# A change to a kernel

A Trainium2 kernel in raw Bass. Each change is traced through the code before it is run; then its result is given, and at the end why.

## The inputs

From the reference program:

~~~python
kernel_name = 'mk_adaln_d2_jaxref_r8_8c9f8e'
~~~

The reference program's inputs, by name, type and shape:

~~~text
L0_attn_x: float32 [8, 512, 128]
L0_attn_Wc_down: float32 [128, 64]
L0_attn_Wq_up: float32 [64, 128]
L0_attn_Wkv_up: float32 [64, 16]
L0_attn_Wc_proj: float32 [128, 128]
L0_ffn_Wr: float32 [128, 8]
L0_ffn_W1: float32 [8, 128, 512]
L0_ffn_b1: float32 [8, 512]
L0_ffn_W2: float32 [8, 512, 128]
L0_ffn_b2: float32 [8, 128]
L0_c: float32 [8, 128]
L0_wmod: float32 [128, 768]
L1_attn_W_qkv: float32 [128, 384]
L1_attn_ln_gamma: float32 [8]
L1_attn_ln_beta: float32 [8]
L1_attn_W_proj: float32 [128, 128]
L1_attn_b_proj: float32 [128]
L1_ffn_W_r: float32 [128, 128]
L1_ffn_W_k: float32 [128, 128]
L1_ffn_W_v: float32 [128, 128]
L1_ffn_mu_r: float32 [128]
L1_ffn_mu_k: float32 [128]
L1_c: float32 [8, 128]
L1_wmod: float32 [128, 768]
~~~

## The kernel

This version passes the check below. Parts that the changes do not touch are left out, as marked.

~~~python
from contextlib import ExitStack
import concourse.bass as bass
from concourse import mybir
F32 = mybir.dt.float32
BF16 = mybir.dt.bfloat16
I32 = mybir.dt.int32
ALU = mybir.AluOpType
ACT = mybir.ActivationFunctionType
AX_X = mybir.AxisListType.X
P = 128
NB, T, D = 8, 512, 128
NT = T // P
NTILE = NB * NT
NH, DH = 16, 8
LAT = 64
NE, DI = 8, 512
CAP = 1024
NC_DI = DI // P
NS = CAP // P
ROW = D + NE
# ... lines 21 to 87 left out
def program(nc, ctx, ins, out):
    def sb(name, shape, dt=F32):
        return ctx.enter_context(nc.sbuf_tensor(name, shape, dt))
    def sem(name):
        return ctx.enter_context(nc.semaphore(name))
# ... lines 93 to 98 left out
    def dram(name, shape, dt):
        return nc.dram_tensor(name, shape, dt, kind="Internal").ap()
    d_q = [dram(f"d_q{i}", [PARTS, DH, NH, T], BF16) for i in range(2)]
    d_k = [dram(f"d_k{i}", [PARTS, DH, T], BF16) for i in range(2)]
    d_m = [dram(f"d_m{i}", [PARTS, 64, P], BF16) for i in range(2)]
    d_y = [dram(f"d_y{i}", [NH, DH + 1, T], F32) for i in range(2)]
    d_r = [dram(f"d_r{i}", [NH, T], F32) for i in range(2)]
# ... lines 106 to 112 stand in the diff
    X = sb("X", [P, NTILE, D])
    ident = sb("ident", [P, P])
    identb = sb("identb", [P, P], BF16)
    maskT = sb("maskT", [P, P], BF16)
    neghalf = sb("neghalf", [P, NT])
# ... lines 118 to 120 left out
    zrow = sb("zrow", [P, D])
    biti = sb("biti", [P, DIGITS + 1, 3], I32)
    bitf = sb("bitf", [P, DIGITS])
    WT = sb("WT", [P, 3, D])
    GG = sb("GG", [P, NB, D])
    WPG = sb("WPG", [P, NB, D])
    WVG = sb("WVG", [P, NB, D])
    BPG = sb("BPG", [P, NB, D])
# ... lines 129 to 137 left out
    SC = sbm("SC", [P, NE, NTILE])
    w1 = sbm("w1", [P, NE, DI])
    w2 = sbm("w2", [P, NE, NC_DI, D])
    b1T = sbm("b1T", [P, NE, NC_DI])
# ... lines 142 to 151 left out
    w_r = sb0("w_r", [P, NE])
# ... lines 153 to 187 left out
    lge = sb0("lge", [P, NT, NE])
    lgx = sb0("lgx", [P, NT, NE])
    lgs = sb0("lgs", [P, NT])
    lgr = sb0("lgr", [P, NT])
    s_x = [sem("x_loaded0"), sem("x_loaded1"), sem("x_loaded_rest")]
    s_w, s_wqkv, s_wrest = sem("weights_loaded"), sem("qkv_weights_loaded"), sem("other_weights_loaded")
    s_eye, s_modT = sem("masks_ready"), sem("mod_columns_done")
    s_qz = sem("queries_cleared")
    s_lw = sem("late_weights_loaded")
    s_phase = sem("phase_done")
    s_downT, s_downT_cp, s_fold, s_fold_cp = (sem("w_down_transposed"), sem("w_down_copied"), sem("w_folded"),
                                              sem("w_fold_copied"))
    s_mod_e, s_silu, s_modps, s_modR = sem("mod_exp"), sem("silu_ready"), sem("mod_ps_full"), sem("mod_rows_done")
# ... lines 201 to 203 left out
    S = {n: sem("a0_" + n) for n in names}
    dnames = ["q_st0", "q_st1", "k_st0", "k_st1", "q_in0", "q_in1", "m_st", "m_in0", "m_in1", "y_st0", "y_st1",
              "yt_in", "lc_in", "r_st", "rl_in", "h_st", "tab_st", "cb_st", "cb_in0", "cb_in1"]
    DS = {n: sem("a0_" + n) for n in dnames}
    s_dve, s_pool = sem("dve_chain"), sem("pool_chain")
    tl_pe, tl_dve, tl_rs = sem("a0_last_pe"), sem("a0_last_dve"), sem("a0_last_rstd")
    tab7 = BPG[:, :, :].rearrange("p b d -> p (b d)")[:, 0:NT * ROW].rearrange("p (i f) -> p i f", f=ROW)
    SCh = WPG[:, 0:2, :].rearrange("p h (e x) -> p h e x", x=P // NE)
    hT7 = GG[:, 0:NT, :].rearrange("p i d -> p (i d)")
# ... lines 213 to 219 left out
    def per_head(name):
        return bass.AP(ins[name].tensor, 0, [[0, NH], [1, DH], [1, 1]])
    late_weights = [
        (w_qkv[:, :], ins["L1_attn_W_qkv"]), (w_proj[:, :], ins["L1_attn_W_proj"]),
        (b_proj[:, :], bass.AP(ins["L1_attn_b_proj"].tensor, 0, [[0, P], [1, D]])),
# ... lines 225 to 230 left out
    ] + [(w2[:, e, :, :], ins["L0_ffn_W2"][e].rearrange("(c p) d -> p c d", p=P)) for e in range(NE)]
    M0 = Misc(misc_order(), 1)
    chains = {}
    def link(eng, s, ins):
        chains[id(s)] = chains.get(id(s), 0) + 1
        ins.then_inc(s, 1)
        eng.wait_ge(s, chains[id(s)])
    def barrier(eng, k):
        eng.drain().then_inc(s_phase, 1)
        eng.wait_ge(s_phase, 5 * k)
    def bc(ap, shape):
        return ap.to_broadcast(shape)
    def tensor_part(pe):
# ... lines 244 to 267 left out
        def scores_T(b, s, half):
# ... lines 269 to 281 left out
            if i == g:
                for c in range(2):
                    part = ps_s[half][:, 512 * c:512 * c + 512].rearrange("p (h q) -> p h q", q=P)
                    eye = bc(identb[64 * c:64 * c + 64, 64 * c:64 * c + 64].unsqueeze(1), [64, 4, 64])
                    for turn in range(2):
                        o = 64 * (c ^ turn)
                        last = nc.tensor.matmul(part[:, :, o:o + 64], (maskT, maskX)[turn][64 * c:64 * c + 64, :], eye,
# ... lines 289 to 291 left out
        def values(t, part):
            b, s = divmod(t, NSTEP)
            g, i = STEPS[s]
            if part == 1:
# ... lines 296 to 305 left out
        def maxima(n, groups):
            for o, k in groups:
                b = n + o
                if not 0 <= b < NB:
                    continue
# ... lines 311 to 321 left out
                nc.tensor.matmul(diag, identb[:, :], bc(maskT[:, :].unsqueeze(1), [P, len(hs), P]),
                                 start=False, stop=True, skip_group_check=True).then_inc(S["mx_full"], 1)
        def misc(kind, b):
# ... lines 325 to 330 left out
            elif kind == "q":
                last = nc.tensor.matmul(m[:, :], w_fold[:, 0:D], hT[:, :], start=True, stop=True)
            elif kind == "k":
# ... lines 334 to 339 left out
            elif kind == "v":
# ... lines 341 to 343 left out
            elif kind == "m":
                pe.wait_ge(S["red_done"], NGRP * (b + 1))
                last = nc.tensor.transpose(m[0:64, 0:P], MX[b % 2][:, :], ident[:, :])
            elif kind == "pj":
# ... lines 348 to 352 left out
            elif kind == "h2":
# ... lines 354 to 356 left out
            elif kind == "lg":
                for i in range(NT):
                    last = nc.tensor.matmul(m[:, NE * i:NE * i + NE], h2T[:, P * i:P * i + P], w_r[:, :],
                                            start=True, stop=True)
            last.then_inc(S["misc_full"], 1)
        def last_rows_T(g, bank_):
# ... lines 363 to 365 left out
            elif g < NT - 1:
# ... lines 367 to 389 left out
        def last_logits(k, bank_, done):
            pe.wait_ge(tl_dve, done)
            for i in range(*TILES[k]):
                last = nc.tensor.matmul(bank_[:, NE * i:NE * i + NE], hT7[:, P * i:P * i + P], w_r[:, :],
# ... lines 394 to 428 left out
    def scalar_part(act):
# ... lines 430 to 460 left out
        def y_out(Y):
            b, g = divmod(Y, NT)
            act.wait_ge(S["pv_done"], NSTEP * b + STEPS.index((g, g)) + 1)
            if Y - 2 >= NT * LB:
                act.wait_ge(tl_pe, Y - 2 - NT * LB + 1)
            elif Y >= 2:
                act.wait_ge(DS[f"y_st{Y % 2}"], 64 * (Y // 2))
            nc.scalar.activation(ysb[Y % 2][:, :], ps_y[:, :], ACT.Copy).then_inc(S["y_ev"], 1)
# ... lines 469 to 494 left out
    def vector_part(dve):
        def lk(ins):
            link(dve, s_dve, ins)
# ... lines 498 to 546 left out
        def misc(kind, b):
# ... lines 548 to 575 left out
            elif kind == "pj":
                full((kind, b))
                nc.vector.tensor_tensor(X[:, NT * b:NT * b + NT, :], X[:, NT * b:NT * b + NT, :],
                                        m[:, :].rearrange("p (i d) -> p i d", i=NT), ALU.add).then_inc(S["misc_free"], 1)
# ... lines 580 to 613 left out
        def last_rows(g, bank_, done):
# ... lines 615 to 618 left out
            nc.vector.tensor_tensor(yrows[:, g, :].rearrange("p (j l d) -> p l j d", j=4, l=4), v4[:, :, :, 0:DH],
                                    bc(r4.unsqueeze(3), [P, 4, 4, DH]), ALU.mult).then_inc(tl_dve, 1)
# ... lines 621 to 624 left out
        def last_add(k, bank_, done):
            lo, hi = TILES[k]
            dve.wait_ge(tl_pe, done)
            lk(nc.vector.tensor_tensor(X[:, NT * LB + lo:NT * LB + hi, :], X[:, NT * LB + lo:NT * LB + hi, :],
                                       bank_[:, P * lo:P * hi].rearrange("p (i d) -> p i d", d=D), ALU.add))
            for i in range(lo, hi):
                last = nc.vector.bn_stats(stat2[:, i, :], X[:, NT * LB + i, :])
# ... lines 632 to 640 left out
        def last_logits(k, bank_, done):
            lo, hi = TILES[k]
            dve.wait_ge(tl_pe, done)
            lg = bank_[:, NE * lo:NE * hi].rearrange("p (i e) -> p i e", e=NE)
# ... lines 645 to 647 left out
            nc.vector.tensor_tensor(lge[:, lo:hi, :], lg, bc(lgm[:, lo:hi].unsqueeze(2), [P, hi - lo, NE]),
# ... lines 649 to 652 left out
        for n in range(-LEAD, NB + TAIL):
            for s in range(NSTEP):
# ... lines 655 to 668 left out
                if 0 <= b < NB and s == 0:
                    dve.wait_ge(s_x[min(b, 2)], 16 if b < 2 else 16 * (NB - 2))
                    norm_stats(X[:, NT * b:NT * b + NT, :], stat, mv[b % 2], S["mv_rdy"])
# ... lines 672 to 674 left out
                if 0 <= b < LB - 1 and s == 0:
# ... lines 676 to 678 left out
                    norm_stats(X[:, NT * b:NT * b + NT, :], stat2, mv2, S["mv2_rdy"])
# ... lines 680 to 694 left out
                if n == LB and s == 6:
# ... lines 696 to 698 left out
                    norm_stats(X[:, NT * b:NT * b + NT, :], stat2, mv2, S["mv2_rdy"])
# ... lines 700 to 734 left out
    def gpsimd_part(pool):
        def lk(ins):
            link(pool, s_pool, ins)
        lk(nc.gpsimd.memset(ident[:, :], 0.0))
        lk(nc.gpsimd.affine_select(out=ident[:, :], in_=ident[:, :], compare_op=ALU.not_equal, fill=1.0, base=0,
                                   pattern=[[-1, P]], channel_multiplier=1))
        lk(nc.gpsimd.memset(identb[:, :], 0.0))
        lk(nc.gpsimd.affine_select(out=identb[:, :], in_=identb[:, :], compare_op=ALU.not_equal, fill=1.0, base=0,
                                   pattern=[[-1, P]], channel_multiplier=1))
        lk(nc.gpsimd.memset(maskT[:, :], 0.0))
        lk(nc.gpsimd.affine_select(out=maskT[:, :], in_=maskT[:, :], compare_op=ALU.is_ge, fill=-BIG, base=0,
                                   pattern=[[-1, P]], channel_multiplier=1))
# ... lines 747 to 758 left out
        def router_tables():
# ... lines 760 to 772 left out
            NG = P // NE
            gv = group.rearrange("p (a b) -> p a b", b=NG)
            lk(nc.gpsimd.affine_select(out=gv, in_=gv, compare_op=ALU.is_ge, fill=0.0, base=0,
                                       pattern=[[-NG, NE], [0, NG]], channel_multiplier=1))
            lk(nc.gpsimd.affine_select(out=gv, in_=gv, compare_op=ALU.is_ge, fill=0.0, base=NG - 1,
                                       pattern=[[NG, NE], [0, NG]], channel_multiplier=-1))
        for n in range(-LEAD, NB + TAIL):
            for s in range(NSTEP):
                b = n + 2
                if 0 <= b < NB and s == 0:
                    pool.wait_ge(S["mv_rdy"], b + 1)
                    lk(nc.gpsimd.tensor_scalar(ve[:, :], mv[b % 2][:, :, 1], EPS, None, ALU.add))
# ... lines 785 to 787 left out
                    norm_apply(xn, X[:, NT * b:NT * b + NT, :], mv[b % 2], rs[b % 2], S["xn_rdy"])
# ... lines 789 to 803 left out
                if 0 <= b < LB - 1 and s == 0:
                    pool.wait_ge(S["mv2_rdy"], b + 1)
                    lk(nc.gpsimd.tensor_scalar(ve2[:, :], mv2[:, :, 1], EPS, None, ALU.add))
# ... lines 807 to 809 left out
                    norm_apply(xn2, X[:, NT * b:NT * b + NT, :], mv2, rs2, S["xn2_rdy"])
                if 0 <= b < LB - 1 and s == 3:
# ... lines 812 to 817 left out
                    lk(nc.gpsimd.tensor_tensor(h, xn2[:, :, :], bc(cb[b % 2][:, 2:3, :], [P, NT, D]), ALU.mult))
                    nc.gpsimd.tensor_tensor(h, h, bc(cb[b % 2][:, 1:2, :], [P, NT, D]),
                                            ALU.add).then_inc(S["h2_rdy"], 1)
# ... lines 821 to 829 left out
        def last_rstd(lo, hi):
            lk(nc.gpsimd.tensor_scalar(ve2[:, lo:hi], mv2[:, lo:hi, 1], EPS, None, ALU.add))
# ... lines 832 to 838 left out
    def sync_part(sp):
# ... lines 840 to 842 left out
        sp.dma_start(X[:, 0:NT, :], xv[0]).then_inc(s_x[0], 16)
# ... lines 844 to 847 left out
        for b in range(1, NB):
            sp.dma_start(X[:, NT * b:NT * b + NT, :], xv[b]).then_inc(s_x[min(b, 2)], 16)
        def y_store(Y):
            b, g = divmod(Y, NT)
            sp.wait_ge(S["y_ev"], Y + 1)
# ... lines 853 to 855 left out
            for j in range(4):
                sp.dma_start(d_y[b % 2][4 * j:4 * j + 4, :, P * g:P * g + P].rearrange("h d q -> d h q"),
                             ysb[Y % 2][32 * j:32 * j + DH + 1, :].rearrange("p (h q) -> p h q", q=P)
                             ).then_inc(DS[f"y_st{Y % 2}"], 16)
        for n in range(-LEAD, NB + TAIL):
            for s in range(NSTEP):
# ... lines 862 to 868 left out
                if 0 <= b < LB and s == 0:
# ... lines 870 to 875 left out
                    sp.dma_start(lc[:, :], bass.AP(y.tensor, DH * T, [[(DH + 1) * T, NH], [64, T // 64], [1, 64]])
                                 ).then_inc(DS["lc_in"], 16)
                    sp.dma_start(yt[:, :], bass.AP(y.tensor, 0, [[(DH + 1) * T, NH], [T, DH], [1, T]])
                                 ).then_inc(DS["yt_in"], 16)
                if 0 <= b < LB and s == 4:
# ... lines 881 to 886 left out
                    sp.dma_start(rl[:, :], bass.AP(r.tensor, 0, [[T, NH], [0, DH], [1, T]])).then_inc(DS["rl_in"], 16)
# ... lines 888 to 890 left out
                if 0 <= n < NB and s == 5:
# ... lines 892 to 895 left out
                    sp.dma_start(cb[n % 2][:, :, :].rearrange("p a d -> p (a d)"),
                                 bass.AP(d_cb.tensor, 3 * D * n, [[0, P], [1, 3 * D]])).then_inc(DS[f"cb_in{n % 2}"], 16)
                b = n + 2
                if 0 <= b < NB and s == 4:
# ... lines 900 to 903 left out
                    for i in range(NT):
                        sp.dma_start(bass.AP(d_k[par].tensor, P * i, [[T, DH], [DH * T, PARTS], [1, P]]),
                                     ks[32 * i:32 * i + DH, :, :]).then_inc(DS[f"k_st{par}"], 16)
                if 0 <= b < NB and s == 5:
                    par = b % 2
                    sp.wait_ge(DS[f"k_st{par}"], 64 * (b // 2 + 1))
                    for c in range(PARTS):
                        sp.dma_start(K[b % QB][24 * c:24 * c + 24, :],
                                     bass.AP(d_k[par].tensor, c * DH * T, [[0, PARTS], [T, DH], [1, T]])
# ... lines 913 to 916 left out
                    for a in range(PARTS):
                        sp.dma_start(bass.AP(d_q[par].tensor, a * D * T, [[T, NH], [NH * T, DH], [1, T]]),
                                     qs[:, a, :]).then_inc(DS[f"q_st{par}"], 16)
                    sp.wait_ge(DS[f"q_st{par}"], 48 * (b // 2 + 1))
                    for c in range(PARTS):
                        sp.dma_start(Q[b % QB][24 * c:24 * c + 24].rearrange("r h q -> r (h q)"),
                                     bass.AP(d_q[par].tensor, 0, [[NH * T, PARTS * DH], [1, NH * T]])
                                     ).then_inc(DS[f"q_in{par}"], 16)
                b = n + 1
                if 0 <= b < NB and s == 7:
# ... lines 927 to 932 left out
                    for a in range(PARTS):
                        sp.dma_start(Q[b % QB][KR + a:KR + a + 1, :, :],
                                     bass.AP(d_m[par].tensor, a * 64 * P, [[P, NH], [NH * P, NT], [1, P]])
                                     ).then_inc(DS[f"m_in{par}"], 16)
                if (s == 7 and 0 <= n - 2 < LB - 2) or (n, s) in ((LB, 4), (NB, 0)):
                    b = n - 2
                    sp.wait_ge(S["misc_free"], M0.full(("h2", b)))
                    sp.dma_start(d_hT[:, T * b:T * b + T], h2T[:, :]).then_inc(DS["h_st"], 16)
# ... lines 941 to 949 stand in the diff
                    sp.dma_start(d_tab[T * b:T * b + T, :].rearrange("(i p) f -> p i f", p=P),
                                 tab[:, :, :]).then_inc(DS["tab_st"], 16)
        sp.wait_ge(tl_dve, 14)
        sp.dma_start(d_hT[:, T * LB:T * NB], hT7).then_inc(DS["h_st"], 16)
        sp.wait_ge(tl_dve, 16)
# ... lines 955 to 961 stand in the diff
    g.X = X
    g.ident = ident
    g.identb = identb
    g.neghalf = neghalf
# ... lines 966 to 977 left out
    g.gamma = gamma
    g.beta = beta
    g.computed = sem("experts_computed")
    g.s_dve, g.s_pool = s_dve, s_pool
# ... lines 982 to 988 stand in the diff
    g.WT, g.GG, g.WPG, g.WVG, g.BPG, g.m1, g.gmean = WT, GG, WPG, WVG, BPG, m1, gmean
    stages = [(tensor_part, scalar_part, vector_part, gpsimd_part, sync_part), moe(nc, ctx, g)]
    mid.close()
    stages.append(block1(nc, ctx, g, out))
# ... lines 993 to 1013 left out
def moe(nc, ctx, g):
# ... lines 1015 to 1017 left out
    def sem(name):
        return ctx.enter_context(nc.semaphore(name))
    def bc(ap, shape):
        return ap.to_broadcast(shape)
    NG = P // NE
    NR = NE - 1
    ITS = (0, 0, 0, 1, 2, 3, 4, 5, 6, 7, 0)
    CHUNK_OF = {it: c for c, it in enumerate(it for it, e in enumerate(ITS) if e == 0)}
    IT_OF = [ITS.index(rx + 1) for rx in range(NR)]
    LOOP = 3
    AHEAD = 2
    GATE = 2 * NS
# ... lines 1030 to 1044 left out
    TH = sb("TH", [P, NE])
    gt = sb("gt", [P, NE, NTILE])
    eq = sb("eq", [P, NE, NTILE])
    sel = sb("sel", [P, NE, NTILE])
    run = sb("run", [P, NE, NTILE])
    pos = sb("pos", [P, NE, NTILE])
    onesv = sb("onesv", [P, NE, NTILE])
    need = sb("need", [P, NE])
    posi = sb("posi", [P, NE, NTILE], I32)
    slot = sb("slot", [P, NE, NTILE], I32)
    stile = sb("stile", [P, NE, NTILE], I32)
    kval = sb("kval", [P, NS])
    ohA = sb("ohA", [P, NTILE, NS])
    slotf = sb("slotf", [P, NE, NTILE])
    A = sb("A", [P, NE, NTILE, 2 * NS], BF16)
    R = [sb(f"R{i}", [P, NTILE, P], BF16) for i in range(2)]
    lst = sb("lst", [P, 2 * NS])
    lstf = sb("lstf", [P, NS])
    idx = sb("idx", [P, NE, NS], I32)
    b2T = sb("b2T", [P, NE])
    OT = [sb(f"OT{i}", [P, 512]) for i in range(2)]
    XG = [sb(f"XG{i}", [P, NS, ROW]) for i in range(4)]
    XT = [sb(f"XT{i}", [P, CAP]) for i in range(2)]
    H = [sb(f"H{i}", [P, NC_DI, 512]) for i in range(2)]
    Y = [sb(f"Y{i}", [P, NS, D]) for i in range(2)]
    XD = [y[:, :, :].rearrange("p k d -> p (k d)") for y in Y] + [sb(f"XD{i}", [P, CAP])[:, :] for i in range(2)]
    YD = sb("YD", [P, NTILE * P])
    gbT = sb("gbT", [P, NB])
    b2g = sb("b2g", [P, NB])
    gate0 = sb("gate0", [P, NTILE])
    g.AC = [sb(f"AC{i}", [P, T // P, D]) for i in range(2)]
# ... lines 1076 to 1083 left out
    ps_r = ph.enter_context(nc.psum_tensor("ps_r", [P, 512], F32))
    consts, r_ps, r_sel = sem("r_consts"), sem("r_products"), sem("r_selections")
    rnd, cnt_rdy, sum_rdy = sem("r_round_chain"), sem("r_counts"), sem("r_sums")
    b2_in = sem("m_b2_loaded")
    SCORES_T, THRESHOLDS, ABOVE, EQUAL, IOTAS, RANKS = range(1, 7)
# ... lines 1089 to 1095 stand in the diff
    s_dve, s_pool = g.s_dve, g.s_pool
    d_in = [sem(f"m_rows_loaded{c}") for c in range(4)]
    gb_ps, gb_cp, b2g_rdy = sem("m_gate_column_ps"), sem("m_gate_column"), sem("m_b2_gated")
    wT_ps, wT_cp, gg_ps, gg_cp = sem("p_wT_ps"), sem("p_wT"), sem("p_gates_ps"), sem("p_gates")
    def link(eng, s, ins):
        g.chains[id(s)] = g.chains.get(id(s), 0) + 1
        ins.then_inc(s, 1)
        eng.wait_ge(s, g.chains[id(s)])
    def gpsimd_part(pool):
        def lk(ins):
            link(pool, s_pool, ins)
        pool.wait_ge(b2_in, 16)
        pool.wait_ge(gb_cp, 1)
        nc.gpsimd.tensor_tensor(b2g[:, :], gbT[:, :], bc(b2T[:, 0:1], [P, NB]), ALU.mult).then_inc(b2g_rdy, 1)
        pool.wait_ge(g.tab_st, 16 * NB)
        def gathers(rx):
# ... lines 1112 to 1138 stand in the diff
    def vector_part(dve):
        def lk(ins):
            link(dve, s_dve, ins)
        V = nc.vector
        V.memset(ones[:, :], 1.0)
# ... lines 1144 to 1151 left out
        with dve.Fori(0, DIGITS // UNROLL) as q:
            for x in range(UNROLL):
                r = UNROLL * q + x
                for k in range(3):
                    last = V.tensor_scalar(hit[k][:, :], ST[:, :], cand[:, k:k + 1].bitcast(F32), None, ALU.is_ge,
                                           ALU.add, accum_out=cnt[:, k:k + 1])
                last.then_inc(cnt_rdy, 1)
                dve.wait_ge(rnd, 4 * r + 1)
                V.tensor_tensor(nxt[:, :], bc(thr[:, 0:1], [P, 3]),
                                biti[:, bass.ds(r + 1, 1), :].rearrange("p o k -> p (o k)"), ALU.bitwise_or)
                dve.wait_ge(sum_rdy, r + 1)
                V.tensor_scalar(took[:, :], ps_r[:, 0:3], float(CAP), None, ALU.is_ge, ALU.add,
                                accum_out=takef[:, 0:1]).then_inc(rnd, 1)
                dve.wait_ge(rnd, 4 * r + 2)
                V.tensor_tensor(take[:, :], takef[:, :], bitf[:, bass.ds(r, 1)], ALU.mult).then_inc(rnd, 1)
                dve.wait_ge(rnd, 4 * r + 3)
                V.tensor_tensor(cand[:, :], nxt[:, :], bc(take[:, 0:1], [P, 3]), ALU.bitwise_or).then_inc(rnd, 1)
# ... lines 1169 to 1171 left out
        V.tensor_copy(thb[:, :], bc(thr[:, :].bitcast(F32), [P, P])).then_inc(r_sel, 1)
        dve.wait_ge(r_ps, THRESHOLDS)
        lk(V.tensor_copy(TH[:, :], ps_r[:, P:2 * P].rearrange("p (e x) -> p e x", x=NG)[:, :, 0]))
        full3 = [P, NE, NTILE]
        V.tensor_tensor(gt[:, :, :], g.SC[:, :, :], bc(TH[:, :].unsqueeze(2), full3), ALU.is_gt).then_inc(r_sel, 1)
        V.tensor_tensor(eq[:, :, :], g.SC[:, :, :], bc(TH[:, :].unsqueeze(2), full3), ALU.is_equal).then_inc(r_sel, 1)
        dve.wait_ge(r_ps, ABOVE)
        lk(V.tensor_reduce(need[:, :], ps_r[:, 256:512].rearrange("p (e t) -> p e t", t=NTILE), AX_X, ALU.add))
        V.tensor_scalar(need[:, :], need[:, :], -1.0, float(CAP), ALU.mult, ALU.add).then_inc(r_sel, 1)
        dve.wait_ge(r_sel, NEEDED)
        def ranks(dst, ps):
            lk(V.tensor_tensor_scan(run[:, :, :].rearrange("p e t -> p (e t)"),
                                    onesv[:, :, :].rearrange("p e t -> p (e t)"), ps[:, 256:512], 0.0, ALU.mult, ALU.add))
            lk(V.tensor_tensor(dst[:, :, :], run[:, :, :], ps[:, 0:256].rearrange("p (e t) -> p e t", t=NTILE), ALU.add))
        dve.wait_ge(r_ps, EQUAL)
        ranks(pos, ps_l)
        lk(V.tensor_tensor(sel[:, :, :], pos[:, :, :], bc(need[:, :].unsqueeze(2), full3), ALU.is_lt))
        lk(V.tensor_tensor(sel[:, :, :], sel[:, :, :], eq[:, :, :], ALU.mult))
        V.tensor_tensor(sel[:, :, :], sel[:, :, :], gt[:, :, :], ALU.add).then_inc(r_sel, 1)
        dve.wait_ge(r_ps, IOTAS)
        V.tensor_copy(iota_p[:, :], ps_r[:, P:P + 1])
        lk(V.tensor_scalar(iota[:, :], ps_r[:, 0:P], -1.0, None, ALU.add))
        lk(V.tensor_scalar(kval[:, :], iota[:, 0:NS], float(P), None, ALU.mult))
# ... lines 1195 to 1198 left out
        lk(V.scalar_tensor_tensor(slotf[:, :, :], slot[:, :, :], 1.0, sel[:, :, :], ALU.add, ALU.mult))
        def tile_onehot(e):
            wide = [P, NTILE, NS]
            lk(V.tensor_tensor(ohA[:, :, :], bc(stile[:, e, :].unsqueeze(2), wide), bc(kval[:, :].unsqueeze(1), wide),
                               ALU.is_equal))
            V.tensor_tensor(A[:, e, :, 0:NS], ohA[:, :, :], bc(iota[:, 0:NTILE].unsqueeze(2), wide), ALU.mult)
            lk(V.tensor_scalar(A[:, e, :, NS:2 * NS], ohA[:, :, :], iota_p[:, 0:1], None, ALU.mult))
        def onehot(rx):
# ... lines 1207 to 1209 left out
            V.tensor_tensor(R[rx % 2][:, :, :], bc(ps_r[:, 0:P].unsqueeze(1), [P, NTILE, P]),
                            bc(slotf[:, rx + 1, :].unsqueeze(2), [P, NTILE, P]), ALU.is_equal).then_inc(R_rdy, 1)
        def index(rx):
            dve.wait_ge(l_ps, rx + 1)
            lk(V.tensor_copy(lst[:, :], ps_l[:, 0:2 * NS]))
            nc.vector.scalar_tensor_tensor(lstf[:, :], lst[:, 0:NS], float(P), lst[:, NS:2 * NS], ALU.mult,
                                           ALU.add).then_inc(l_free, 1)
            dve.wait_ge(l_free, rx + 1)
            V.tensor_copy(idx[:, rx + 1, :], lstf[:, :]).then_inc(idx_rdy, 1)
        for rx in range(AHEAD):
            onehot(rx)
            index(rx)
        V.tensor_tensor(gate0[:, :], sel[:, 0, :], g.SC[:, 0, :], ALU.mult)
        qk4 = g.w_qkv[:, 0:2 * D].rearrange("c (h d) -> c h d", d=DH)
        lk(V.tensor_reduce(g.gmean[:, :], qk4, AX_X, ALU.add))
        V.scalar_tensor_tensor(qk4, bc(g.gmean[:, :].unsqueeze(2), [P, 2 * NH, DH]), -1.0 / DH, qk4, ALU.mult, ALU.add)
# ... lines 1226 to 1237 stand in the diff
            if e:
                if rx + AHEAD < NR:
# ... lines 1240 to 1261 stand in the diff
        dve.wait_ge(g.computed, 3)
    def tensor_part(pe):
        T_ = nc.tensor
        for h in range(2):
            last = T_.transpose(ps_x[1][:, P * h:P * h + P], SCh[:, h, :, :].rearrange("p e t -> p (e t)"), g.ident[:, :])
# ... lines 1267 to 1269 left out
        def lists(rx):
# ... lines 1271 to 1277 left out
            for t in range(NTILE):
                last = T_.matmul(ps_l[:, 0:2 * NS], R[rx % 2][:, t, :], A[:, rx + 1, t, :], start=(t == 0), stop=(t == NTILE - 1))
# ... lines 1280 to 1287 left out
        def first(it, h, c):
            u = NC_DI * (2 * it + h) + c
            e = ITS[it]
            if c == 0 and e:
                pe.wait_ge(x_cp, 2 * (e - 1) + h + 1)
            elif c == 0 and h == 0:
                pe.wait_ge(d_in[CHUNK_OF[it]], 16)
            if u >= 2:
                pe.wait_ge(h_cp, u - 1)
            rows = XT[(e - 1) % 2] if e else XD[CHUNK_OF[it]]
            T_.matmul(ps_h[u % 2][:, :], g.w1[:, e, P * c:P * c + P], rows[:, 512 * h:512 * h + 512],
                      start=True, stop=True).then_inc(h_ps, 1)
# ... lines 1300 to 1311 stand in the diff
        def outputs_T(it, h):
            pe.wait_ge(o_cp, 2 * it + h + 1)
            for k in range(4):
# ... lines 1315 to 1322 stand in the diff
                o = CAP * c + 512 * h + P * k
                last = T_.transpose(ps_o[h][:, P * k:P * k + P], YD[:, o:o + P], g.ident[:, :])
            last.then_inc(oT_ps, 1)
        def dense(k):
# ... lines 1327 to 1334 left out
        def gates(b):
            pe.wait_ge(l_free, min(b + AHEAD + 1, NR))
# ... lines 1337 to 1368 left out
        lists(0)
        for k in range(38, 42):
            dense(k)
        lists(1)
# ... lines 1373 to 1378 stand in the diff
            e, j = ITS[it], it - LOOP
            for h in range(2):
                for c in range(NC_DI):
                    if ITS[it - 1] and e and h == 0 and c == 2:
                        outputs_T(it - 1, 1)
                    first(it, h, c)
            if e and e - 1 + AHEAD < NR:
                lists(e - 1 + AHEAD)
            if it + 1 < len(ITS) and ITS[it + 1]:
# ... lines 1388 to 1390 left out
            for h in range(2):
                for c in range(NC_DI):
                    second(it, h, c)
            if e:
# ... lines 1395 to 1403 stand in the diff
        pe.wait_ge(g.computed, 3)
    def scalar_part(act):
        act.wait_ge(gb_ps, 1)
        nc.scalar.activation(gbT[:, :], ps_l[:, 0:NB], ACT.Copy).then_inc(gb_cp, 1)
# ... lines 1408 to 1412 left out
        def gelu(it, h):
            if it >= 1:
                act.wait_ge(o_ps, 2 * it - 1 + h)
            for c in range(NC_DI):
                u = NC_DI * (2 * it + h) + c
                act.wait_ge(h_ps, u + 1)
                nc.scalar.activation(H[h][:, c, :], ps_h[u % 2][:, :], ACT.Gelu,
                                     bias=g.b1T[:, ITS[it], c:c + 1]).then_inc(h_cp, 1)
        def out_copy(it, h):
            e = ITS[it]
# ... lines 1423 to 1429 stand in the diff
                b = 2 * c + h
                nc.scalar.activation(YD[:, CAP * c + 512 * h:CAP * c + 512 * h + 512], ps_o[h][:, :], ACT.Identity,
                                     bias=b2g[:, b:b + 1], scale=gbT[:, b:b + 1]).then_inc(o_cp, 1)
        act.wait_ge(b2g_rdy, 1)
        for it in range(len(ITS)):
            for h in range(2):
                gelu(it, h)
            if it >= LOOP and it + 1 < len(ITS) and ITS[it + 1]:
                for h in range(2):
                    rows_copy(ITS[it], h)
            for h in range(2):
                out_copy(it, h)
            if it == LOOP - 1:
# ... lines 1443 to 1449 left out
    def sync_part(sp):
        sp.dma_start(b2T[:, :], g.ins["L0_ffn_b2"].rearrange("e d -> d e"), allow_slow_non_contiguous=True
                     ).then_inc(b2_in, 16)
        for c in range(len(CHUNK_OF)):
# ... lines 1454 to 1460 stand in the diff
    return tensor_part, scalar_part, vector_part, gpsimd_part, sync_part
LEAD1, TAIL1 = 3, 4
NU = 2 * NT
HU = NH // 2
DV = DH + 1
# ... lines 1466 to 1490 left out
def block1(nc, ctx, g, out):
# ... lines 1492 to 1494 left out
    def sem(name):
        return ctx.enter_context(nc.semaphore(name))
    def bc(ap, shape):
        return ap.to_broadcast(shape)
    X, modT, ident = g.X, g.modT, g.ident
    wqk = g.w_qkv[:, 0:2 * D]
    GG, WPG, WVG, BPG, WT, m1 = g.GG, g.WPG, g.WVG, g.BPG, g.WT, g.m1
    AC, stat = g.AC, g.bstat
# ... lines 1503 to 1546 left out
    S = {n: sem("b1_" + n) for n in names}
    k_in = [sem(f"b1_keys_in{i}") for i in range(2)]
    first_keys, head_rdy = sem("b1_first_keys"), sem("b1_head_mask")
    acc_in, o_st = [sem(f"b1_acc_in{i}") for i in range(2)], sem("b1_out_stored")
    s_dve, s_pool = g.s_dve, g.s_pool
    M = Misc([x for U in SLOTS1 for x in AT1[U]], 3)
    def link(eng, s, ins):
        g.chains[id(s)] = g.chains.get(id(s), 0) + 1
        ins.then_inc(s, 1)
        eng.wait_ge(s, g.chains[id(s)])
# ... lines 1557 to 1562 left out
    def full(eng, u):
        eng.wait_ge(S[f"misc_full{M.bank(u)}"], M.full(u))
    def free(u):
        return S[f"misc_free{M.bank(u)}"]
    def evacuated(eng, u):
        eng.wait_ge(free(u), M.full(u))
    def rows(b):
        return X[:, NT * b:NT * b + NT, :]
    def norm_stats(lk, src, st, m_, rdy):
        V = nc.vector
# ... lines 1573 to 1578 left out
    def newton(eng, lk):
        v_, y_, w_ = var[:, :, :], rq[:, :, :], nwt[:, :, :]
        for step in range(3):
            lk(eng.tensor_tensor(w_, v_, y_, ALU.mult))
            lk(eng.tensor_tensor(w_, w_, y_, ALU.mult))
            lk(eng.tensor_scalar(w_, w_, -0.5, 1.5, ALU.mult, ALU.add))
            last = eng.tensor_tensor(y_, y_, w_, ALU.mult)
# ... lines 1586 to 1588 left out
    def first_rows(dve):
        V = nc.vector
        def lk(ins):
            link(dve, s_dve, ins)
        dve.wait_ge(acc_in[0], 16)
        lk(V.tensor_tensor(AC[0][:, :, :], AC[0][:, :, :], bc(GG[:, 0:1, :], [P, NT, D]), ALU.mult))
        lk(V.tensor_tensor(rows(0), rows(0), AC[0][:, :, :], ALU.add))
        norm_stats(lk, rows(0), stat, mv[0], S["mv"])
    def first_root(pool):
        G = nc.gpsimd
        pool.wait_ge(S["mv"], 1)
        link(pool, s_pool, G.tensor_scalar(ve[0][:, :], mv[0][:, :, 1], EPS, None, ALU.add))
        G.tensor_tensor(rs[0][:, :], ve[0][:, :], g.neghalf[:, :], ALU.pow).then_inc(S["rs"], 1)
    def load_acc(sp, b):
        sp.dma_start(AC[b % 2][:, :, :], g.d_acc[T * b:T * b + T, :].rearrange("(i p) d -> p i d", p=P)
# ... lines 1604 to 1608 left out
    def tensor_part(pe):
        T_ = nc.tensor
        def misc(kind, b):
# ... lines 1612 to 1619 left out
            elif kind[:2] == "qk":
# ... lines 1621 to 1629 left out
            elif kind == "kT" or kind == "qT":
# ... lines 1631 to 1634 left out
            elif kind[0] == "n":
# ... lines 1636 to 1639 left out
            elif kind == "yT":
# ... lines 1641 to 1643 left out
            elif kind == "pj":
# ... lines 1645 to 1647 left out
            elif kind == "gT":
# ... lines 1649 to 1651 left out
            elif kind == "ck":
# ... lines 1653 to 1656 left out
            elif kind == "cr":
# ... lines 1658 to 1661 left out
            elif kind == "kv":
# ... lines 1663 to 1716 left out
    def scalar_part(act):
        A_ = nc.scalar
        A_.activation(KB[1][:, :, :].rearrange("p h (a d) -> p (h a) d", d=D), bc(g.zrow[:, :].unsqueeze(1), [P, HU * T // D, D]),
                      ACT.Copy).then_inc(S["kz"], 1)
        def misc(kind, b):
# ... lines 1722 to 1727 left out
            elif kind[:2] == "qk":
# ... lines 1729 to 1744 left out
            elif kind == "kT":
# ... lines 1746 to 1748 left out
                elif b >= 2:
# ... lines 1750 to 1758 left out
            elif kind == "qT":
# ... lines 1760 to 1764 left out
            elif kind == "yT":
                full(act, u)
                A_.activation(yT[:, :], m[:, :], ACT.Copy).then_inc(free(u), 1)
            elif kind == "gT":
# ... lines 1769 to 1806 left out
    def vector_part(dve):
        V = nc.vector
        def lk(ins):
            link(dve, s_dve, ins)
# ... lines 1811 to 1820 left out
        def squares_sum(i, b):
# ... lines 1822 to 1825 left out
            V.tensor_reduce(var[:, i, :], sq[t % 2][:, :].rearrange("p (h d) -> p h d", d=DH), AX_X,
                            ALU.add).then_inc(S["var"], 1)
# ... lines 1828 to 1850 left out
        for U in SLOTS1:
# ... lines 1852 to 1873 left out
            for b in at1("rq0", U):
# ... lines 1875 to 1879 left out
                V.tensor_scalar(rq[:, :, :].bitcast(I32), half[:, :, :], -1.0, RSQRT_MAGIC, ALU.mult,
                                ALU.add).then_inc(S["rq0"], 1)
# ... lines 1882 to 1916 left out
    def gpsimd_part(pool):
        G = nc.gpsimd
        def lk(ins):
            link(pool, s_pool, ins)
# ... lines 1921 to 1928 left out
        def add_acc(b):
# ... lines 1930 to 1932 left out
            G.tensor_tensor(rows(b), rows(b), a[:, :, :], ALU.add).then_inc(S["xadd"], 1)
        add_acc(1)
        lk(G.memset(head[:, :], 1.0))
        lk(G.affine_select(out=head[:, :], in_=head[:, :], compare_op=ALU.is_ge, fill=0.0, base=0,
                           pattern=[[-DH, NH]], channel_multiplier=1))
        lk(G.affine_select(out=head[:, :], in_=head[:, :], compare_op=ALU.is_ge, fill=0.0, base=DH - 1,
                           pattern=[[DH, NH]], channel_multiplier=-1))
        G.tensor_tensor(pair[:, :], head[:, 0:HU], head[:, HU:NH], ALU.add).then_inc(head_rdy, 1)
# ... lines 1941 to 1943 left out
        for U in SLOTS1:
# ... lines 1945 to 1947 left out
            for b in at1("xo", U):
                evacuated(pool, ("kv", b))
                G.tensor_tensor(rows(b), rows(b), OU[:, :, :], ALU.add).then_inc(S["xo"], 1)
            for b in at1("bias", U):
                pool.wait_ge(S["xn"], b + 1)
                G.tensor_tensor(rows(b), rows(b), bc(BPG[:, b:b + 1, :], [P, NT, D]), ALU.add).then_inc(S["bp"], 1)
# ... lines 1954 to 1974 left out
    def sync_part(sp):
        ov = out.rearrange("b (i p) d -> b p i d", p=P)
        for U in SLOTS1:
# ... lines 1978 to 1991 left out
            for b in at1("xo", U):
                sp.wait_ge(S["xo"], b + 1)
                sp.dma_start(ov[b], rows(b)).then_inc(o_st, 16)
# ... lines 1995 to 2015 left out
~~~

## The check

Each version is built for the chip and then run in the instruction-level simulator with its race detector on. The run must end, and the outputs must be finite and agree with the reference within bounds. A version can fail by a data race, a semaphore race, a deadlock, NaN or inf, wrong values, a read of memory that it has not written, or a refusal by the build. The simulator fills memory that was never written with NaN and refuses most reads of bytes that still belong to an earlier tile. The race detector takes semaphore waits and drains, with what follows from them, as order. Queue order serves between TensorE's matmuls and transposes, except in the row-tile case below; on another engine it does not order a compute instruction's write after an earlier compute instruction's read, whatever the distance. It also counts as data races, when nothing orders them, two engines on one PSUM bank and 32-partition quadrant, reads included; two matmuls from different row tiles of one tiling mode into one bank and quadrant; and two Pool instructions in which different Q7 cores both read or both write the same 16 partitions, the cores being counted from each operand's start partition. A wait on an engine's compute instruction covers its earlier compute instructions. Most reads of SBUF or PSUM bytes last written under another tensor's name are refused, padding included.

## Change 1, to the kernel above

~~~diff
--- before.py
+++ after.py
@@ -106,7 +106,7 @@
     d_cb = dram("d_cb", [NB, 3 * D], F32)
     d_tab = dram("d_tab", [NB * T, ROW], F32)
     d_hT = dram("d_hT", [D, NB * T], F32)
-    d_acc = dram("d_acc", [NB * T, D], F32)
+    d_reg = [dram(f"d_reg{i}", [NB * T, D], F32) for i in range(NE - 1)]
     bank = [a0.enter_context(nc.psum_tensor(f"bank{i}", [P, 512], F32)) for i in range(4)]
     ps_s = [a0.enter_context(nc.psum_tensor(f"ps_s{i}", [P, 1024], F32)) for i in range(2)]
     ps_mx, ps_y, ps_misc = bank[0:2], bank[2], bank[3]
@@ -941,9 +941,6 @@
                 if 0 <= n < NB and s == 9:
                     for dst, src in late_weights[n::NB]:
                         sp.dma_start(dst, src, allow_slow_non_contiguous=True).then_inc(s_lw, 16)
-                    if n == 0:
-                        sp.dma_start(d_acc.rearrange("(i p) d -> p i d", p=P),
-                                     bc(zrow[:, :].unsqueeze(1), [P, NTILE, D])).then_inc(s_lw, 16)
                 b = n - 2
                 if 0 <= b < LB and s == 9:
                     sp.wait_ge(S["tab_rdy"], b + 1)
@@ -955,7 +952,7 @@
         sp.dma_start(d_tab[T * LB:T * NB, :].rearrange("(i p) f -> p i f", p=P), tab7).then_inc(DS["tab_st"], 16)
         sp.wait_ge(DS["tab_st"], 16 * LB)
         sp.wait_ge(DS["h_st"], 16 * LB)
-        sp.wait_ge(s_lw, 16 * (len(late_weights) + 1))
+        sp.wait_ge(s_lw, 16 * len(late_weights))
         barrier(sp, 1)
     a0.close()
     g = Shared()
@@ -982,7 +979,7 @@
     g.d_hT, g.h_st = d_hT, DS["h_st"]
     g.SCh, g.upper, g.upm, g.group, g.tab_st = SCh, upper, upm, group, DS["tab_st"]
     g.d_tab = d_tab
-    g.d_acc = d_acc
+    g.d_reg, g.d_acc = d_reg, d_reg[NE - 2]
     g.chains = chains
     g.ins = ins
     g.zrow, g.biti, g.bitf = zrow, biti, bitf
@@ -1089,7 +1086,12 @@
     THR_ROWS, IS_ABOVE, IS_EQUAL, NEEDED, SELECTED = range(1, 6)
     R_rdy, l_ps, l_free, idx_rdy = sem("m_onehot"), sem("m_list_ps"), sem("m_list_copied"), sem("m_idx")
     gat = [[sem(f"m_gathered{i}_{h}") for h in range(2)] for i in range(4)]
-    scat = sem("m_scattered")
+    scat = [sem(f"m_scattered{i}") for i in range(2)]
+    zeroed, sum_rd, sum_in = sem("m_regions_zeroed"), sem("m_sums_read"), [sem(f"m_region_rows{i}") for i in range(2)]
+    first_in = sem("m_first_region")
+    part = [YD[:, T * b:T * b + T] for b in range(2 * LOOP)] + [XD[2][:, 0:T], XD[2][:, T:2 * T]]
+    def scattered(eng, rx):
+        eng.wait_ge(scat[rx % 2], 16 * NS * (rx // 2 + 1))
     x_ps, x_cp, h_ps, h_cp, o_ps, o_cp, oT_ps, y_rdy = (sem("m_" + n) for n in
                                                         ("xT_ps", "xT_copied", "h_ps", "gelu", "out_ps", "out_copied",
                                                          "out_transposed", "y"))
@@ -1112,27 +1114,27 @@
             pool.wait_ge(idx_rdy, rx + 1)
             if rx >= 4:
                 pool.wait_ge(x_ps, 2 * (rx - 4) + 2)
-                pool.wait_ge(y_rdy, 2 * (rx - 4) + 2)
+                pool.wait_ge(y_rdy, 2 * LOOP + 2 * (rx - 4) + 2)
             for k in range(NS):
                 nc.gpsimd.indirect_dma_start(out=XG[rx % 4][:, k, :], out_offset=None, in_=g.d_tab,
                                              in_offset=bass.IndirectOffsetOnAxis(ap=idx[:, rx + 1, k:k + 1], axis=0)
                                              ).then_inc(gat[rx % 4][k // 4], 16)
         def scatters(rx):
-            if rx >= 1:
-                pool.wait_ge(scat, 16 * NS * rx)
+            if rx == 0:
+                pool.wait_ge(zeroed, 16 * NR)
             for k in range(NS):
                 if k % 4 == 0:
-                    pool.wait_ge(y_rdy, 2 * rx + k // 4 + 1)
-                nc.gpsimd.indirect_dma_start(out=g.d_acc, out_offset=bass.IndirectOffsetOnAxis(ap=idx[:, rx + 1, k:k + 1], axis=0),
-                                             in_=Y[rx % 2][:, k, :], in_offset=None,
-                                             compute_op=ALU.add).then_inc(scat, 16)
+                    pool.wait_ge(y_rdy, 2 * LOOP + 2 * rx + k // 4 + 1)
+                nc.gpsimd.indirect_dma_start(out=g.d_reg[rx], out_offset=bass.IndirectOffsetOnAxis(ap=idx[:, rx + 1, k:k + 1], axis=0),
+                                             in_=Y[rx % 2][:, k, :], in_offset=None).then_inc(scat[rx % 2], 16)
         for rx in range(AHEAD):
             gathers(rx)
         for rx in range(NR):
             if rx + AHEAD < NR:
                 gathers(rx + AHEAD)
             scatters(rx)
-        pool.wait_ge(scat, 16 * NS * NR)
+        for rx in range(NR - 2, NR):
+            scattered(pool, rx)
         pool.drain()
         g.first_root(pool)
         pool.wait_ge(g.computed, 3)
@@ -1226,12 +1228,31 @@
         V.tensor_scalar(g.m1[:, :], g.mu[:, :], -1.0, 1.0, ALU.mult, ALU.add)
         def dense_outputs(c):
             for h in range(2):
-                dve.wait_ge(oT_ps, 2 * NR + 2 * c + h + 1)
+                dve.wait_ge(oT_ps, 2 * (c + (NR if c == LOOP else 0)) + h + 1)
                 for i in range(4):
                     t = NS * c + 4 * h + i
                     last = V.scalar_tensor_tensor(g.X[:, t, :], ps_o[h][:, P * i:P * i + P], gate0[:, t:t + 1], g.X[:, t, :],
                                                   ALU.mult, ALU.add)
                 last.then_inc(y_rdy, 1)
+        def add_region(rx):
+            if rx == 1:
+                dve.wait_ge(first_in, 16 * NB)
+            for b in range(NB):
+                k = NB * (rx - 1) + b
+                dve.wait_ge(sum_in[k % 2], 16 * (k // 2 + 1))
+                if rx >= 2:
+                    dve.wait_ge(sum_rd, k - NB + 1)
+                V.tensor_tensor(part[b], part[b], g.AC[k % 2][:, :, :].rearrange("p i d -> p (i d)"), ALU.add
+                                ).then_inc(sum_rd, 1)
+        def add_sums():
+            dve.wait_ge(sum_rd, NB * (NR - 2))
+            for b in range(NB):
+                p3 = part[b].rearrange("p (i d) -> p i d", d=D)
+                lk(V.tensor_tensor(p3, p3, bc(g.GG[:, b:b + 1, :], [P, T // P, D]), ALU.mult))
+                Xb = g.X[:, T // P * b:T // P * b + T // P, :]
+                V.tensor_tensor(Xb, Xb, p3, ALU.add)
+        for c in range(LOOP):
+            dense_outputs(c)
         for it in range(LOOP, len(ITS)):
             e, j = ITS[it], it - LOOP
             rx = e - 1
@@ -1240,22 +1261,22 @@
                     onehot(rx + AHEAD)
                     index(rx + AHEAD)
                 for h in range(2):
-                    dve.wait_ge(oT_ps, 2 * rx + h + 1)
+                    dve.wait_ge(oT_ps, 2 * LOOP + 2 * rx + h + 1)
                     if rx >= 2 and h == 0:
-                        dve.wait_ge(scat, 16 * NS * (rx - 1))
+                        scattered(dve, rx - 2)
                     dve.wait_ge(gat[rx % 4][h], 16 * 4 * (rx // 4 + 1))
                     V.tensor_tensor(Y[rx % 2][:, 4 * h:4 * h + 4, :], ps_o[h][:, :].rearrange("p (k d) -> p k d", d=D),
                                     bc(XG[rx % 4][:, 4 * h:4 * h + 4, D + e:D + e + 1], [P, 4, D]),
                                     ALU.mult).then_inc(y_rdy, 1)
-            else:
-                for c in range(LOOP):
-                    dense_outputs(c)
             dve.wait_ge(gg_ps, j + 1)
             gate = [ps_l[:, GATE + D * k:GATE + D * k + D] for k in range(3)]
             V.tensor_copy(g.GG[:, j, :], gate[0])
             V.tensor_tensor(g.WPG[:, j, :], gate[1], g.w_proj[:, :], ALU.mult)
             V.tensor_tensor(g.BPG[:, j, :], gate[1], g.b_proj[:, :], ALU.mult)
             V.scalar_tensor_tensor(g.WVG[:, j, :], gate[2], 0.5, g.WT[:, 2, :], ALU.mult, ALU.mult).then_inc(gg_cp, 1)
+            if rx >= 2:
+                add_region(rx - 1)
+        add_sums()
         g.first_rows(dve)
         dense_outputs(LOOP)
         dve.drain().then_inc(g.computed, 1)
@@ -1300,12 +1321,10 @@
         def second(it, h, c):
             if c == 0:
                 pe.wait_ge(h_cp, NC_DI * (2 * it + h + 1))
-                if it == len(ITS) - 1:
-                    pe.wait_ge(y_rdy, 2 * (NR + LOOP - 1) + h + 1)
-                elif it >= 1 and ITS[it - 1] == 0:
+                if it >= LOOP:
+                    pe.wait_ge(y_rdy, 2 * (it - 1) + h + 1)
+                elif it >= 1:
                     pe.wait_ge(o_cp, 2 * it - 1 + h)
-                elif it >= 1:
-                    pe.wait_ge(y_rdy, 2 * (ITS[it - 1] - 1) + h + 1)
             last = T_.matmul(ps_o[h][:, :], g.w2[:, ITS[it], c, :], H[h][:, c, :], start=(c == 0), stop=(c == NC_DI - 1))
             if c == NC_DI - 1:
                 last.then_inc(o_ps, 1)
@@ -1315,8 +1334,10 @@
                 last = T_.transpose(ps_o[h][:, P * k:P * k + P], OT[h][:, P * k:P * k + P], g.ident[:, :])
             last.then_inc(oT_ps, 1)
         def dense_outputs_T(c, h):
-            if c < LOOP:
-                pe.wait_ge(y_rdy, 2 * (NR - 1 + c) + h + 1)
+            if c == 0:
+                pe.wait_ge(o_cp, 2 * (LOOP - 1) + h + 1)
+            elif c < LOOP:
+                pe.wait_ge(y_rdy, 2 * (c - 1) + h + 1)
             else:
                 pe.wait_ge(o_cp, 2 * len(ITS) - 1 + h)
             for k in range(4):
@@ -1373,6 +1394,9 @@
         for k in range(42, 48):
             dense(k)
         mix_weights_T()
+        for c in range(LOOP):
+            for h in range(2):
+                dense_outputs_T(c, h)
         for h in range(2):
             rows_T(0, h)
         for it in range(LOOP, len(ITS)):
@@ -1395,9 +1419,6 @@
                 outputs_T(it, 0)
             if e == NR:
                 outputs_T(it, 1)
-                for c in range(LOOP):
-                    for h in range(2):
-                        dense_outputs_T(c, h)
         for h in range(2):
             dense_outputs_T(LOOP, h)
         pe.drain().then_inc(g.computed, 1)
@@ -1423,7 +1444,7 @@
             act.wait_ge(o_ps, 2 * it + h + 1)
             if e:
                 if e >= 2:
-                    act.wait_ge(oT_ps, 2 * (e - 2) + h + 1)
+                    act.wait_ge(oT_ps, 2 * LOOP + 2 * (e - 2) + h + 1)
                 nc.scalar.activation(OT[h][:, :], ps_o[h][:, :], ACT.Identity, bias=b2T[:, e:e + 1]).then_inc(o_cp, 1)
             else:
                 c = CHUNK_OF[it]
@@ -1454,7 +1475,24 @@
             if c == len(CHUNK_OF) - 1:
                 sp.wait_ge(g.h_st, 16 * NB)
             sp.dma_start(XD[c], g.d_hT[:, CAP * c:CAP * c + CAP]).then_inc(d_in[c], 16)
-        sp.wait_ge(scat, 16 * NS * NR)
+        for rx in range(NR):
+            sp.dma_start(g.d_reg[rx].rearrange("(i p) d -> p i d", p=P), bc(g.zrow[:, :].unsqueeze(1), [P, NTILE, D])
+                         ).then_inc(zeroed, 16)
+        for rx in range(NR - 1):
+            scattered(sp, rx)
+            for b in range(NB):
+                rows = g.d_reg[rx][T * b:T * b + T, :].rearrange("(i p) d -> p i d", p=P)
+                if rx == 0:
+                    if b == 0:
+                        sp.wait_ge(oT_ps, 2 * LOOP)
+                    sp.dma_start(part[b].rearrange("p (i d) -> p i d", d=D), rows).then_inc(first_in, 16)
+                    continue
+                k = NB * (rx - 1) + b
+                if k >= 2:
+                    sp.wait_ge(sum_rd, k - 1)
+                sp.dma_start(g.AC[k % 2][:, :, :], rows).then_inc(sum_in[k % 2], 16)
+        scattered(sp, NR - 1)
+        sp.wait_ge(sum_rd, NB * (NR - 2))
         g.first_loads(sp)
         sp.wait_ge(g.computed, 3)
     ph.close()
~~~

### Trace

1. Hunks in order.
 - `d_acc` becomes seven DRAM tensors `d_reg[0..6]`, each [4096,128] F32.
 - The zero store of `d_acc` goes. The final `s_lw` wait drops by one DMA.
 - `g.d_acc` is `d_reg[6]`.
 - New semaphores: `scat[0..1]`, `zeroed`, `sum_rd`, `sum_in[0..1]`, `first_in`. `part[0..7]` views `YD` and `XD[2]`.
 - Pool: `y_rdy` offsets shift by 6. Scatters are plain writes, one region per expert.
 - DVE: `dense_outputs(0..2)` moves to the front; `add_region` and `add_sums` are new.
 - PE: `second`, `dense_outputs_T` and its place change. ACT: `oT_ps` offset.
 - SP: zeroing, region loads, new tail.

2. Removed zero store. Its increment counted in `16 * (len(late_weights) + 1)`; the new wait is `16 * len(late_weights)`, matching the remaining DMAs of the loop `late_weights[n::NB]`. Other `s_lw` waits, if any, are in left-out lines. `zrow` is now read after `barrier(sp, 1)`, and block1 still reads it as zeros.

3. `oT_ps` numbering. PE now issues the dense transposes of c=0,1,2 first (counts 1..6), then experts in order (`outputs_T(it,0)`, then `outputs_T(it-1,1)` in the next trip, with it=9 issuing both), 7..20, then chunk 3, 21..22. DVE waits: dense c=0 1+h, c=2 5+h, c=3 `2*(3+7)+h+1` = 21+h; expert rx=0 7+h, rx=6 19+h. ACT before rewriting `OT[h]`: e=2 waits 7+h, which is rx=0's transposes. All agree.

4. `y_rdy` numbering. DVE issues dense 1..6, experts 7..20, chunk 3 21..22. `second(it,h)` at it=3 waits 5+h, dense c=2's evacuation of `ps_o[h]`; it=4 waits 7+h, rx=0; it=10 waits 19+h, rx=6. For it=1,2 it waits `o_cp` 2*it-1+h, ACT's copy of the preceding trip. Pool's `scatters(rx)` waits 6+2rx+1 or +2, and `gathers(4)` waits 8. Each names the right reader or writer.

5. Can PE hit `ps_o` while ACT or DVE reads it? `dense_outputs_T(0,h)` waits `o_cp` 5+h, which is `out_copy(2,h)`. c=1 waits `y_rdy` 1+h, c=2 waits 3+h: the DVE reads of the preceding chunk. Chunk 3 waits `o_cp` 21+h, ACT's it=10 copy. For the data, c=0 h=1 has waited `o_cp` 6, so `YD` chunks 0..2 are all written; c=0 h=0 needs count 1 and has 5. The body of `mix_weights_T`, and which bank it fills, is left out, so a clash there cannot be read from the page.

6. Early start and deadlock. PE reaches the dense transposes after `lists(0)`, `lists(1)` and `dense(42..47)`. DVE reaches `dense_outputs(0)` after `index(1)`, which needs only `lists(1)`. ACT's `out_copy(2)` precedes its left-out it==LOOP-1 block, so it does not depend on the later `rows_T(0)`. No cycle shows.

7. `part` storage. `YD` slices 0..5 cover columns 0..3071 of 4096; chunk 3 uses 3072..4095, so ACT's late `YD` write misses them. `part[6..7]` is `XD[2]`, 1024 columns. It was loaded under `d_in[2]` and read by PE's `first(2)`. SP waits `oT_ps` 6 before loading; that transpose is later on PE than `first(2)` and than all reads of chunks 0..2, and a wait covers earlier instructions of that engine. The old input DMA is ordered through PE's `d_in` wait. The tensor names stay the same.

8. Scatter regions. Zeroing increments `zeroed` 7 times to 112; pool waits `16 * NR` = 112 before the first scatter. The Trainium skill's page on DMA says two DMAs on one queue are unordered and only the full semaphore count orders them; this wait is full. Can a plain write lose what an add kept? Each expert owns a region and each selected token has one slot, so rows within a region are distinct, as that page demands of a scatter.

9. Shared `scat`. Scatters rx and rx+2 use one semaphore. Could rx+2 help fill rx's count? Scatter rx+2 needs `y_rdy` of rx+2, and DVE runs `scattered(dve, rx)` before writing that `Y`. So all 128 of rx have landed first. Counts: rx=0 128, rx=1 128, rx=5 384, rx=6 512. The same wait protects the reuse of `Y[rx%2]`.

10. Region sums. SP loads region 0 into `part` with `first_in` reaching 128, and DVE waits exactly that at rx=1. Regions 1..5 go through `AC[k%2]`, k=0..39. At k=0,1 there is no wait; k=2 waits `sum_rd` 1, meaning k=0 was read; k=39 waits 38. DVE waits `sum_in[k%2]` 16*(k//2+1), with one load in flight per slot. For rx=2, b=0, k=8: `sum_rd` 1 orders the in-place read after rx=1's write. The in-place operands are [P,512] F32 in SBUF, legal for DVE.

11. Does `add_region` stall a chain? At rx=2, DVE calls `add_region(1)` after Y(2). It needs scatter 1, which pool issues after `gathers(3)`, which needs `idx_rdy` 4 from `index(3)` in DVE's rx=1 trip. At rx=6, `add_region(5)` needs scatter 5, whose pool trip issues no gathers ahead of it. `gathers(6)` in pool's rx=4 trip needs `index(6)`, issued in DVE's rx=4 trip after `add_region(2)`, which needs only scatter 2. For e=0, rx is -1, so no call is made. Calls 1..5 give 40 = `NB * (NR - 2)`, as both tails expect.

12. `add_sums` and X. The `sum_rd` 40 wait covers every `part` write and the earlier dense X writes. `GG[:, 7]` is copied in trip j=7, after that count; its read at b=7 follows the `lk` at b=0, whose wait covers the copy. Each X update follows an `lk` on its product. `first_rows` starts with an `lk` before touching `rows(0)`, so the last X writes are ordered; `dense_outputs(3)` on tiles 24..31 also comes after those links. `gate0` is followed by an `lk` on `gmean` before any dense read.

13. Arithmetic. X gains the dense part, GG times regions 0..5, and in block1 GG times region 6 through `g.d_acc`. Every expert is counted once; only the fp32 order changes.

14. Tail. SP waits `scattered(sp, 6)` and `sum_rd` 40 before `first_loads`, so `AC` is free and region 6 complete. `computed` still gathers drains before the stage ends. SBUF does not grow; six semaphores are added, and the total is partly in left-out lines.

15. Weighing. No printed line yields a fault. The riskiest new access is SP's load into `part` over `YD` and `XD[2]`, closed by `sp.wait_ge(oT_ps, 2 * LOOP)`. What remains is the unseen `mix_weights_T` bank and the semaphore total. The forecast is a pass.

Verdict before the run: it passes the check (chance of passing: 84 in 100).

### Result

The version passed the check. It also gave the right result on a Trainium2 chip.

## Why change 1 passed

A near version failed with a data race:

~~~text
RaceCondition: Single-core race (core 0)
WRITE(AC0) without proper synchronization with prior op READ(AC0) which is DVE instruction #1014, but this WRITE is only synchronized with DVE instructions through #1007. The current op is SDMA packets on HWDGE queue of SP (qSPDynamicHW) engines 0,1,2,3,4,5,6,7,8,9,10,11,12,13,14,15 (#398 on engine 0).
Prior Instruction I-9499 : DVE TensorTensor wait:S[m_sums_read]>=27 out=[dt.float32@YD_set+1024:[[4096, 128], [1, 512]]] in=[dt.float32@YD_set+1024:[[4096, 128], [1, 512]], dt.float32@AC0_set:[[512, 128], [1, 512]]] op=AluOpType.add  update:S[m_sums_read]++1
[cut]
~~~

From that version to this one:

~~~diff
--- before.py
+++ after.py
@@ -1277,5 +1277,4 @@
             if rx >= 2:
                 add_region(rx - 1)
-        add_region(NR - 2)
         add_sums()
         g.first_rows(dve)
~~~

The easiest break is the count that hands AC to the next stage. In the loop, `if rx >= 2:` calls `add_region(rx - 1)` for rx = 2..6, so regions 1 to 5 are added once, k = 0..39, and `sum_rd` ends at 40. SP's `sp.wait_ge(sum_rd, NB * (NR - 2))` is 8·5 = 40, so `g.first_loads(sp)` follows every read of AC. Its body is left out, but the write in the message is an SP DMA into AC0, and the printed `load_acc(sp, b)` of the next stage is an SP load into `AC[b % 2]`.

The near version adds `add_region(NR - 2)`, a second `add_region(5)`. Its k runs 32..39 again and its `sum_in` waits are already met, so it reads stale AC rows and raises `sum_rd` to 48, while SP still goes at 40.

The message fits. `wait:S[m_sums_read]>=27` gives k = 34, b = 2, `YD_set+1024` and AC0; the first k = 34 read lies under count 40, so the prior op is the repeated one. The numbers agree: after the 40th increment come the four DVE instructions of trip j = 7 and then k = 32, 33 and 34, which are the seven from #1007 to #1014. The repeat would also add wrong rows to `part`: AC then holds region 5's rows of b = 6 and 7, or what the next stage has loaded over them (not run past the race). The rule is in the message: DVE was synchronized only through #1007, and the read is #1014. The skill page on DMA adds that a DMA waits on no semaphore itself; any wait is the issuing sequencer's.

The trace in hindsight. The forecast was right. Step 11 decided it with "Calls 1..5 give 40", and steps 10 and 14 used that count for AC. Step 11 also says `add_region(2)` "needs only scatter 2"; that is false, since it also waits on `sum_in` and `sum_rd`, and SP first passes `scattered(sp, 0)` and `scattered(sp, 1)`. The conclusion stands: scatters 0 and 1 come earlier, and in SP's region loop the loads behind `sum_in` wait only for scatters, for `oT_ps` 6 and for earlier DVE reads.

Steps 5 and 6 rested on left-out bodies, and step 14 on the unseen `first_loads` and the semaphore total. The pass settles those doubts for the simulator, and the chip run gave the right result. No second fault was named.

To carry over. When a buffer is handed on by a wait for a fixed count, count every call that increments it, loop and tail alike: one call past that count leaves reads that the wait does not cover.
